# Three-row windowed cross-attention with squared-ReLU weights and a residual add

A Trainium2 kernel in raw Bass, and a series of changes to it. Each change is traced through the code, then its result is given.

Each token indexes a row of its batch's context and attends to that row and its two neighbours, with per-head squared-ReLU weights whose denominator is bounded from below. TensorE projects queries, keys and values from operands split into a high and a low part, gathers the window by multiplying `onehot` with a `table` built by DMA, and projects the result through `wo`; ScalarE and VectorE make most of the splits, and the copies, products and weights. GpSimd splits columns, weighs most value windows and adds most residual rows into `x_sb`, which SyncE stores. `path_flag` selects one of two programs on every engine: `NEAR`, when every index lies in block 0, builds the tables two batches ahead, and `ANY` builds ten blocks for each batch. Each engine runs eight batches of four tiles, and named semaphores with running counts order every shared buffer.

## The inputs

The reference program's inputs, by name, type and shape:

~~~text
x: float32 [8, 512, 256]
ctx_1024: float32 [8, 512, 256]
itok_BxS_0_255: int32 [8, 512]
L0_xattn_gamma_q: float32 [256]
L0_xattn_gamma_kv: float32 [256]
L0_xattn_Wq: float32 [256, 256]
L0_xattn_Wk: float32 [256, 256]
L0_xattn_Wv: float32 [256, 256]
L0_xattn_Wo: float32 [256, 256]
~~~

## The kernel

This version passes the check below.

~~~python
from contextlib import ExitStack
import concourse.bass as bass
from concourse import mybir
F32 = mybir.dt.float32
F32R = mybir.dt.float32r
I32 = mybir.dt.int32
ALU = mybir.AluOpType
ACT = mybir.ActivationFunctionType
AX = mybir.AxisListType
B, S, D, H = 8, 512, 256, 16
HD = D // H
P = 128
KC = D // P
TPB = S // P
NT = B * TPB
WIN = 3
BLK = 64
ROWS = BLK + WIN - 1
NBLK = S // BLK + 2
EPS_RMS = 1.1920929e-07
EPS_DEN = 1e-06
SQ_SCALE = (HD * EPS_DEN / D) ** 0.5
DEN_LEAST = HD * EPS_DEN * EPS_RMS
AHEAD = 2
LAG = TPB
WARM = 10
PARTS = ((0, 0), (1, 0), (0, 1))
class Path:
    def __init__(self, blocks, ahead):
        self.blocks = blocks
        self.ahead = ahead
    def units(self, b):
        if self.ahead:
            return [(b, b)]
        return [(b * len(self.blocks) + c, c) for c in range(len(self.blocks))]
NEAR = Path([0], True)
ANY = Path(list(range(-1, NBLK - 1)), False)
def is_first(n):
    return isinstance(n, int) and n == 0
def is_last(b):
    return isinstance(b, int) and b == B - 1
def makes_table(path, b):
    return path.ahead and not (isinstance(b, int) and b + AHEAD >= B)
def first_tile(b, i):
    return is_first(b) and i == 0
def wait_all(eng, *waits):
    for _, n in waits:
        if not isinstance(n, int):
            eng.compute_val(n)
    for sem, n in waits:
        eng.wait_ge(sem, n)
def over_batches(eng, body, alone=1):
    for b in range(alone):
        body(b)
    with eng.Fori(alone, B - AHEAD) as b:
        body(b)
    for b in range(B - AHEAD, B):
        body(b)
def window_attention(nc, x_rows, x_cols, ctx_rows, ctx_cols, idx_cols, idx_all, gammas, wq, wkv, wo, out):
    with ExitStack() as stack:
        def sb(name, shape, dt=F32):
            return stack.enter_context(nc.sbuf_tensor(name, shape, dt))
        def pb(name, shape):
            return stack.enter_context(nc.psum_tensor(name, shape, F32))
        def sem(name):
            return stack.enter_context(nc.semaphore(name))
        wo_raw = sb("wo_raw", [P, KC, D])
        wq_hl = sb("wq_hl", [P, 2, KC, D], F32R)
        wkv_hl = sb("wkv_hl", [P, 2, KC, 2 * D], F32R)
        wo_hl = sb("wo_hl", [P, 2, KC, D], F32R)
        gamma_sb = sb("gamma_sb", [P, 2, KC])
        gq_sb = gamma_sb[:, 0, :]
        gkv_sb = gamma_sb[:, 1, :]
        ident = sb("ident", [P, P])
        ones = sb("ones", [P, P])
        idx_sb = sb("idx_sb", [P, NT], I32)
        idx_max = sb("idx_max", [P, 1])
        idx_min = sb("idx_min", [P, 1])
        above = sb("above", [P, 1])
        outside = sb("outside", [P, 1])
        path_flag = sb("path_flag", [1, 1], I32)
        x_sb = sb("x_sb", [P, NT, D])
        xT = sb("xT", [P, TPB, KC, P])
        xT_hl = sb("xT_hl", [P, TPB, 2, KC, P], F32R)
        idx_bc = sb("idx_bc", [P, B, S], I32)
        row_i32 = sb("row_i32", [P, 1], I32)
        row_and = sb("row_and", [P, 1], I32)
        row_of = sb("row_of", [P, 1])
        minus_row = sb("minus_row", [P, 1])
        far = sb("far", [P, 2 * P])
        onehot = sb("onehot", [P, NBLK, P], F32R)
        cT = sb("cT", [P, NBLK, KC * ROWS])
        cT_hl = sb("cT_hl", [P, 2, KC, ROWS], F32R)
        c_rows = sb("c_rows", [ROWS, NBLK, D])
        c_sq = sb("c_sq", [ROWS, D])
        c_ss = sb("c_ss", [ROWS, NBLK])
        c_var = sb("c_var", [ROWS, NBLK])
        c_root = sb("c_root", [ROWS, NBLK])
        c_r0 = sb("c_r0", [ROWS, NBLK])
        c_r0sq = sb("c_r0sq", [ROWS, NBLK])
        c_vr = sb("c_vr", [ROWS, NBLK])
        c_fix = sb("c_fix", [ROWS, NBLK])
        c_rms = sb("c_rms", [ROWS, NBLK])
        kv_hi = sb("kv_hi", [ROWS, 2 * D], F32R)
        kv_lo = sb("kv_lo", [ROWS, 2 * D], F32R)
        table = sb("table", [P, max(B, NBLK), WIN, 2 * D], F32R)
        x_sq = sb("x_sq", [P, D])
        x_ss = sb("x_ss", [P, TPB])
        q_sb = sb("q_sb", [P, 2, D])
        prod = sb("prod", [P, 2, WIN * D])
        score = sb("score", [P, TPB, WIN * H])
        w_raw = sb("w_raw", [P, 2, WIN * H])
        den = sb("den", [P, 2, H])
        den_max = sb("den_max", [P, 2, H])
        den_inv = sb("den_inv", [P, 2, H])
        w_sb = sb("w_sb", [P, TPB, WIN * H])
        v_sb = sb("v_sb", [P, TPB, WIN * D])
        wq_raw = v_sb[:, TPB - 1, 0:KC * D].rearrange("p (k n) -> p k n", k=KC)
        wv = sb("wv", [P, 2, WIN * D])
        aT_hl = sb("aT_hl", [P, 2, 2, KC, P], F32R)
        o_sb = sb("o_sb", [P, TPB, D])
        wkv_raw = o_sb[:, :, :].rearrange("p t d -> p (t d)").rearrange("p (k n) -> p k n", k=KC)
        k_ps = pb("k_ps", [P, 2, 512])
        v_ps = pb("v_ps", [P, 2, 512])
        q_ps = pb("q_ps", [P, 512])
        a_ps = pb("a_ps", [P, 512])
        o_ps = pb("o_ps", [P, 512])
        kv_ps = pb("kv_ps", [P, 512])
        k_win = k_ps[:, :, :].rearrange("p a b -> p (a b)")
        v_win = v_ps[:, :, :].rearrange("p a b -> p (a b)")
        idx_here = sem("idx_here")
        wkv_here = sem("wkv_here")
        wq_here = sem("wq_here")
        wo_here = sem("wo_here")
        wkv_high = sem("wkv_high")
        wkv_split = sem("wkv_split")
        wq_high = sem("wq_high")
        wq_split = sem("wq_split")
        wo_high = sem("wo_high")
        wo_split = sem("wo_split")
        ones_ready = sem("ones_ready")
        ident_ready = sem("ident_ready")
        outside_step = sem("outside_step")
        outside_summed = sem("outside_summed")
        flag_ready = sem("flag_ready")
        row_step = sem("row_step")
        xT_loaded = [sem(f"xT_loaded{i}") for i in range(0, TPB, 2)]
        xT_high = sem("xT_high")
        xT_split = sem("xT_split")
        x_loaded = sem("x_loaded")
        idx_loaded = sem("idx_loaded")
        ctx_loaded = sem("ctx_loaded")
        ctx_squared = sem("ctx_squared")
        ctx_var = sem("ctx_var")
        ctx_root = sem("ctx_root")
        rms_step = sem("rms_step")
        ctx_rms = sem("ctx_rms")
        cT_high = sem("cT_high")
        cT_split = sem("cT_split")
        kv_ready = sem("kv_ready")
        hi_ready = sem("hi_ready")
        lo_ready = sem("lo_ready")
        table_loaded = sem("table_loaded")
        onehot_ready = sem("onehot_ready")
        far_ready = sem("far_ready")
        x_squared = sem("x_squared")
        q_ready = sem("q_ready")
        q_copied = sem("q_copied")
        k_ready = sem("k_ready")
        v_ready = sem("v_ready")
        v_copied = sem("v_copied")
        prod_ready = sem("prod_ready")
        score_ready = sem("score_ready")
        squared_ready = sem("squared_ready")
        den_step = sem("den_step")
        w_ready = sem("w_ready")
        wv_ready = sem("wv_ready")
        wv_here = sem("wv_here")
        aT_ready = sem("aT_ready")
        aT_high = sem("aT_high")
        aT_split = sem("aT_split")
        o_ready = sem("o_ready")
        o_copied = sem("o_copied")
        res_ready = sem("res_ready")
        end_ready = sem("end_ready")
        stored = sem("stored")
        idx_pairs = idx_bc[:, :, :].rearrange("p b (i t) -> p (b i) t", t=2 * P)
        idx_tiles = idx_bc[:, :, :].rearrange("p b (i t) -> p (b i) t", t=P)
        def weigh(engine, i):
            return engine.tensor_tensor(
                wv[:, i % 2, :].rearrange("p (a d) -> p a d", d=HD), v_sb[:, i, :].rearrange("p (a d) -> p a d", d=HD),
                w_sb[:, i, :].unsqueeze(2).to_broadcast([P, WIN * H, HD]), ALU.mult)
        def a_bank(t):
            return (a_ps, q_ps)[t % 2]
        def o_bank(t):
            return (o_ps, kv_ps)[t % 2]
        block = stack.enter_context(nc.Block())
        def either(eng, run):
            eng.wait_ge(flag_ready, 1)
            flag = eng.value_load(path_flag[0:1, 0:1], min_val=0, max_val=P)
            with eng.If(flag == 0):
                run(NEAR)
            with eng.Else():
                run(ANY)
        @block.sync
        def _(sp):
            def load_columns(b, i):
                sp.dma_start(xT[:, i:i + 2, :, :], x_cols[b, i // 2]).then_inc(xT_loaded[i // 2], 16)
            def load_tokens(b):
                if not is_first(b):
                    sp.wait_ge(x_loaded, b * 16)
                    sp.wait_ge(idx_loaded, b * 16)
                sp.dma_start(idx_bc[:, b, :], idx_cols[b].partition_broadcast(P)).then_inc(idx_loaded, 16)
                sp.dma_start(x_sb[:, :, :].rearrange("p (b i) d -> p b i d", i=TPB)[:, b, :, :],
                             x_rows[b]).then_inc(x_loaded, 16)
            sp.dma_start(idx_sb[:, :], idx_all).then_inc(idx_here, 16)
            sp.dma_start(gamma_sb[:, :, :], gammas).then_inc(wkv_here, 16)
            sp.dma_start(wkv_raw[:, :, :], wkv).then_inc(wkv_here, 16)
            sp.dma_start(cT[:, 0:1, :], ctx_cols[0:1, 1].rearrange("b p k r -> p b (k r)")).then_inc(ctx_loaded, 16)
            sp.dma_start(c_rows[:, 0:1, :], ctx_rows[0:1, 1].rearrange("b r d -> r b d")).then_inc(ctx_loaded, 16)
            sp.dma_start(wq_raw[:, :, :], wq).then_inc(wq_here, 16)
            load_columns(0, 0)
            load_tokens(0)
            sp.wait_ge(ctx_loaded, 32)
            sp.dma_start(cT[:, 1:B, :], ctx_cols[1:B, 1].rearrange("b p k r -> p b (k r)")).then_inc(ctx_loaded, 16)
            sp.dma_start(c_rows[:, 1:B, :], ctx_rows[1:B, 1].rearrange("b r d -> r b d")).then_inc(ctx_loaded, 16)
            load_columns(0, 2)
            sp.dma_start(wo_raw[:, :, :], wo).then_inc(wo_here, 16)
            def load_context(b):
                if not is_first(b):
                    sp.wait_ge(cT_split, b * NBLK)
                sp.wait_ge(ctx_loaded, (b + 2) * 32)
                sp.wait_ge(ctx_squared, b * NBLK) if not is_first(b) else None
                sp.dma_start(c_rows[:, :, :], ctx_rows[b].rearrange("c r d -> r c d")).then_inc(ctx_loaded, 16)
                sp.dma_start(cT[:, :, :], ctx_cols[b].rearrange("c p k r -> p c (k r)")).then_inc(ctx_loaded, 16)
            def place_table(u, slot, tiles=None):
                if tiles is None:
                    sp.wait_ge(hi_ready, u + 1)
                else:
                    wait_all(sp, (v_ready, tiles), (hi_ready, u + 1))
                dst = table[:, slot, :, :]
                for j in range(WIN):
                    sp.dma_start(dst[0:BLK, j, :].bitcast(F32), kv_hi[j:j + BLK, :].bitcast(F32)).then_inc(table_loaded, 16)
                sp.wait_ge(lo_ready, u + 1)
                for j in range(WIN):
                    sp.dma_start(dst[BLK:P, j, :].bitcast(F32), kv_lo[j:j + BLK, :].bitcast(F32)).then_inc(table_loaded, 16)
            def store(b, i):
                if is_last(b):
                    sp.wait_ge(end_ready, i + 2)
                else:
                    sp.wait_ge(res_ready, TPB * b + i + 2)
                rows = x_sb[:, :, :].rearrange("p (b i) d -> p b i d", i=TPB)
                sp.dma_start(out[b][:, i:i + 2, :], rows[:, b, i:i + 2, :]).then_inc(stored, 16)
            def run(path):
                if path.ahead:
                    place_table(0, 0)
                def body(b):
                    if not path.ahead:
                        load_context(b)
                        for u, slot in path.units(b):
                            place_table(u, slot, TPB * b if slot == 0 and not is_first(b) else None)
                    if path.ahead and not (is_first(b) or is_last(b)):
                        place_table(b + 1, b + 1)
                    for i in range(0, TPB, 2):
                        if not is_last(b):
                            sp.wait_ge(xT_split, TPB * b + i + 2)
                            load_columns(b + 1, i)
                        if i == 0 and not is_last(b):
                            load_tokens(b + 1)
                        if path.ahead and first_tile(b, i):
                            place_table(1, 1)
                    if not (isinstance(b, int) and b < 2):
                        store(b - 2, 0)
                        store(b - 2, 2)
                over_batches(sp, body, alone=2)
                for b in range(B - 2, B):
                    store(b, 0)
                    store(b, 2)
                sp.wait_ge(stored, 16 * 2 * B)
            either(sp, run)
        @block.gpsimd
        def _(pool):
            nc.gpsimd.memset(ones[:, :], 1.0).then_inc(ones_ready, 1)
            nc.gpsimd.iota(row_i32[:, :], pattern=[[0, 1]], base=0, channel_multiplier=1).then_inc(row_step, 1)
            pool.wait_ge(ones_ready, 1)
            nc.gpsimd.affine_select(out=ident[:, :], in_=ones[:, :], compare_op=ALU.is_equal, fill=0.0, base=0,
                                    pattern=[[-1, P]], channel_multiplier=1).then_inc(ident_ready, 1)
            def split_columns(t, i):
                pool.wait_ge(xT_high, t + 1)
                nc.gpsimd.tensor_tensor(xT_hl[:, i, 1, :, :], xT[:, i, :, :], xT_hl[:, i, 0, :, :].bitcast(F32),
                                        ALU.subtract).then_inc(xT_split, 1)
            def residual(t, i):
                pool.wait_ge(o_copied, t + 1)
                nc.gpsimd.tensor_tensor(x_sb[:, t, :], o_sb[:, i % TPB, :], x_sb[:, t, :], ALU.add).then_inc(res_ready, 1)
            def run(path):
                split_columns(0, 0)
                split_columns(1, 1)
                pool.wait_ge(wo_here, 16)
                nc.gpsimd.tensor_copy(wo_hl[:, 0, :, :], wo_raw[:, :, :]).then_inc(wo_high, 1)
                pool.wait_ge(wo_high, 1)
                nc.gpsimd.tensor_tensor(wo_hl[:, 1, :, :], wo_raw[:, :, :], wo_hl[:, 0, :, :].bitcast(F32),
                                        ALU.subtract).then_inc(wo_split, 1)
                for i in range(2, TPB):
                    split_columns(i, i)
                def body(b):
                    for i in range(TPB):
                        t = TPB * b + i
                        if not is_last(b):
                            split_columns(t + TPB, i)
                        if is_last(b) and i == 2:
                            continue
                        pool.wait_ge(w_ready, 2 * b + i // 2 + 1)
                        pool.wait_ge(v_copied, t + 1)
                        if not is_first(b) or i >= 2:
                            pool.wait_ge(aT_ready, t - 1)
                        weigh(nc.gpsimd, i).then_inc(wv_ready, 1)
                        if is_last(b) and i == 3:
                            residual(NT - LAG - 1, 3)
                        elif not is_first(b) or i == 3:
                            residual(t - 3, (i + 1) % TPB)
                over_batches(pool, body)
            either(pool, run)
        @block.scalar
        def _(act):
            act.wait_ge(ones_ready, 1)
            nc.scalar.activation(c_root[0:1, 0:1], ones[0:1, 0:1], ACT.Sqrt)
            def ctx_square(u, slot, loads):
                act.wait_ge(ctx_loaded, loads)
                if not is_first(u):
                    act.wait_ge(ctx_squared, u)
                nc.scalar.activation(c_sq[:, :], c_rows[:, slot, :], ACT.Square,
                                     accum_out=c_ss[:, :].unsqueeze(2)[:, slot, :]).then_inc(ctx_squared, 1)
            def ctx_sqrt(g, slots):
                act.wait_ge(ctx_var, g + 1)
                nc.scalar.activation(c_root[:, slots], c_var[:, slots], ACT.Sqrt).then_inc(ctx_root, 1)
            def ctx_high(u, slot):
                if isinstance(u, int) and u < 2:
                    act.wait_ge(ctx_loaded, 32 * (u + 1))
                if not is_first(u):
                    act.wait_ge(kv_ready, u)
                nc.scalar.activation(cT_hl[:, 0, :, :].rearrange("p k r -> p (k r)"), cT[:, slot, :],
                                     ACT.Copy).then_inc(cT_high, 1)
            def kv_high(g, u, slot):
                act.wait_ge(kv_ready, u + 1)
                act.wait_ge(ctx_rms, g + 1)
                if not is_first(u):
                    act.wait_ge(table_loaded, u * 32 * WIN)
                nc.scalar.activation(kv_hi[:, :], kv_ps[0:ROWS, :], ACT.Copy,
                                     scale=c_rms[:, :].unsqueeze(2)[:, slot, :]).then_inc(hi_ready, 1)
            def columns_high(t, i, loads):
                act.wait_ge(xT_loaded[i // 2], loads)
                nc.scalar.activation(xT_hl[:, i, 0, :, :], xT[:, i, :, :], ACT.Copy).then_inc(xT_high, 1)
            def index_distance(pair):
                if not is_first(pair):
                    act.wait_ge(onehot_ready, 2 * pair)
                nc.scalar.activation(far[:, :], idx_pairs[:, pair, :], ACT.Abs, bias=minus_row[:, :]).then_inc(far_ready, 1)
            def make_onehot(i):
                nc.scalar.activation(onehot[:, i:i + 2, :].rearrange("p i t -> p (i t)"), far[:, :], ACT.Relu, bias=1.0, scale=-1.0).then_inc(onehot_ready, 2)
            def attention_high(t, i, bank=a_ps):
                act.wait_ge(aT_ready, t + 1)
                nc.scalar.activation(aT_hl[:, i % 2, 0, :, :].rearrange("p k t -> p (k t)"), bank[:, 0:D],
                                     ACT.Copy).then_inc(aT_high, 1)
            def copy_out(t, i):
                act.wait_ge(o_ready, t + 1)
                nc.scalar.activation(o_sb[:, i % TPB, :], o_ps[:, 0:D], ACT.Copy).then_inc(o_copied, 1)
            def run(path):
                act.wait_ge(wkv_here, 32)
                for k in range(KC):
                    nc.scalar.activation(wkv_hl[:, 0, k, :], wkv_raw[:, k, :], ACT.Copy,
                                         scale=gkv_sb[:, k:k + 1]).then_inc(wkv_high, 1)
                    if path.ahead and k == 0:
                        ctx_square(0, 0, 32)
                if path.ahead:
                    ctx_high(0, 0)
                    ctx_sqrt(0, slice(0, 1))
                act.wait_ge(wq_here, 16)
                for k in range(KC):
                    last = nc.scalar.activation(wq_hl[:, 0, k, :], wq_raw[:, k, :], ACT.Copy, scale=gq_sb[:, k:k + 1])
                last.then_inc(wq_high, 1)
                columns_high(0, 0, 16)
                columns_high(1, 1, 16)
                if path.ahead:
                    act.wait_ge(row_step, 3)
                    act.wait_ge(idx_loaded, 16)
                    index_distance(0)
                    kv_high(0, 0, 0)
                    act.wait_ge(far_ready, 1)
                    make_onehot(0)
                if path.ahead:
                    ctx_high(1, 1)
                    for u in range(1, B):
                        ctx_square(u, u, 64)
                    ctx_sqrt(1, slice(1, B))
                def body(b):
                    if not path.ahead:
                        for u, slot in path.units(b):
                            ctx_square(u, slot, 32 * (b + 3))
                        ctx_sqrt(b, slice(0, NBLK))
                        for u, slot in path.units(b):
                            ctx_high(u, slot)
                            kv_high(b, u, slot)
                    for i in range(TPB):
                        t = TPB * b + i
                        if not is_first(b):
                            attention_high(t - LAG, i)
                        if makes_table(path, b) and i == 0:
                            ctx_high(b + AHEAD, b + AHEAD)
                        act.wait_ge(q_ready, t + 1)
                        if not is_first(b) or i >= 2:
                            act.wait_ge(prod_ready, t - 1)
                        nc.scalar.activation(q_sb[:, i % 2, :], q_ps[:, 0:D], ACT.Copy).then_inc(q_copied, 1)
                        if i < 2:
                            if not is_first(b):
                                act.wait_ge(q_ready, t - 1)
                            columns_high(t + 2, i + 2, 16 * (b + 1))
                        elif not is_last(b):
                            act.wait_ge(q_ready, t - 1)
                            columns_high(t + 2, i - 2, 16 * (b + 2))
                        if path.ahead and first_tile(b, i):
                            kv_high(1, 1, 1)
                        if makes_table(path, b) and i == 3:
                            kv_high(1, b + AHEAD, b + AHEAD)
                        if path.ahead and i % 2 == 0 and not (is_last(b) and i == 2):
                            if i == 2:
                                act.wait_ge(idx_loaded, 16 * (b + 2))
                            index_distance(2 * b + i // 2 + 1)
                        if path.ahead and i % 2 == 1 and not (is_last(b) and i == 3):
                            act.wait_ge(far_ready, 2 * b + i // 2 + 2)
                            if not first_tile(b, i - 1):
                                act.wait_ge(v_ready, t - 1)
                            make_onehot((i + 1) % TPB)
                        act.wait_ge(v_ready, t + 1)
                        if not is_first(b):
                            act.wait_ge(wv_ready, t - TPB + 1)
                        nc.scalar.activation(v_sb[:, i, :], v_win[:, 0:WIN * D], ACT.Copy).then_inc(v_copied, 1)
                        if i == 0:
                            act.wait_ge(x_loaded, 16 * (b + 1))
                        if not first_tile(b, i):
                            act.wait_ge(x_squared, t)
                        if not is_first(b):
                            act.wait_ge(w_ready, 2 * b + i // 2 - 1)
                        nc.scalar.activation(x_sq[:, :], x_sb[:, t, :], ACT.Square, scale=SQ_SCALE,
                                             accum_out=x_ss[:, i:i + 1]).then_inc(x_squared, 1)
                        if not is_first(b):
                            copy_out(t - LAG, i)
                over_batches(act, body)
                for t in range(NT - LAG, NT):
                    attention_high(t, t, a_bank(t))
            either(act, run)
        @block.vector
        def _(dve):
            dve.wait_ge(idx_here, 16)
            nc.vector.tensor_reduce(idx_max[:, :], idx_sb[:, :], AX.X, ALU.max)
            nc.vector.tensor_reduce(idx_min[:, :], idx_sb[:, :], AX.X, ALU.min).then_inc(outside_step, 1)
            dve.wait_ge(outside_step, 1)
            nc.vector.tensor_scalar(above[:, :], idx_max[:, :], float(BLK - 1), None, ALU.is_gt).then_inc(outside_step, 1)
            dve.wait_ge(outside_step, 2)
            nc.vector.scalar_tensor_tensor(outside[:, :], idx_min[:, :], 0.0, above[:, :], ALU.is_lt,
                                           ALU.max).then_inc(outside_step, 1)
            dve.wait_ge(row_step, 1)
            nc.vector.tensor_scalar(row_and[:, :], row_i32[:, :], BLK - 1, None, ALU.bitwise_and).then_inc(row_step, 1)
            dve.wait_ge(row_step, 2)
            nc.vector.tensor_copy(row_of[:, :], row_and[:, :])
            nc.vector.tensor_scalar(minus_row[:, :], row_and[:, :], -1.0, None, ALU.mult).then_inc(row_step, 1)
            dve.wait_ge(outside_summed, 1)
            nc.vector.tensor_copy(path_flag[0:1, 0:1], q_ps[0:1, 0:1]).then_inc(flag_ready, 1)
            dve.wait_ge(row_step, 3)
            def ctx_variance(g, slots, n):
                dve.wait_ge(ctx_squared, n)
                if not is_first(g):
                    dve.wait_ge(ctx_rms, g)
                nc.vector.tensor_scalar(c_var[:, slots], c_ss[:, slots], 1.0 / D, EPS_RMS, ALU.mult, ALU.add).then_inc(ctx_var, 1)
            def ctx_norms(g, slots):
                dve.wait_ge(ctx_root, g + 1)
                nc.vector.reciprocal(c_r0[:, slots], c_root[:, slots]).then_inc(rms_step, 1)
                dve.wait_ge(rms_step, 4 * g + 1)
                nc.vector.tensor_tensor(c_r0sq[:, slots], c_r0[:, slots], c_r0[:, slots], ALU.mult).then_inc(rms_step, 1)
                dve.wait_ge(rms_step, 4 * g + 2)
                nc.vector.tensor_tensor(c_vr[:, slots], c_r0sq[:, slots], c_var[:, slots], ALU.mult).then_inc(rms_step, 1)
                dve.wait_ge(rms_step, 4 * g + 3)
                nc.vector.tensor_scalar(c_fix[:, slots], c_vr[:, slots], -0.5, 1.5, ALU.mult, ALU.add).then_inc(rms_step, 1)
                dve.wait_ge(rms_step, 4 * g + 4)
                nc.vector.tensor_tensor(c_rms[:, slots], c_r0[:, slots], c_fix[:, slots], ALU.mult).then_inc(ctx_rms, 1)
            def ctx_low(u, slot):
                dve.wait_ge(cT_high, u + 1)
                nc.vector.tensor_tensor(cT_hl[:, 1, :, :].rearrange("p k r -> p (k r)"), cT[:, slot, :],
                                        cT_hl[:, 0, :, :].rearrange("p k r -> p (k r)").bitcast(F32),
                                        ALU.subtract).then_inc(cT_split, 1)
            def kv_low(u, slot):
                dve.wait_ge(hi_ready, u + 1)
                nc.vector.scalar_tensor_tensor(kv_lo[:, :], kv_ps[0:ROWS, :], c_rms[:, :].unsqueeze(2)[:, slot, :],
                                               kv_hi[:, :].bitcast(F32), ALU.mult, ALU.subtract).then_inc(lo_ready, 1)
            def make_onehots(path, t):
                if not is_first(t):
                    dve.wait_ge(v_ready, t)
                for c, blk in enumerate(path.blocks):
                    last = nc.vector.tensor_scalar(onehot[:, c, :], idx_tiles[:, t, :], float(BLK * blk), row_of[:, :],
                                                   ALU.subtract, ALU.is_equal)
                last.then_inc(onehot_ready, 1)
            def attention_low(t, i, bank=a_ps):
                dve.wait_ge(aT_high, t + 1)
                nc.vector.tensor_tensor(aT_hl[:, i % 2, 1, :, :].rearrange("p k t -> p (k t)"), bank[:, 0:D],
                                        aT_hl[:, i % 2, 0, :, :].rearrange("p k t -> p (k t)").bitcast(F32),
                                        ALU.subtract).then_inc(aT_split, 1)
            def residual(t):
                dve.wait_ge(o_ready, t + 1)
                nc.vector.tensor_tensor(x_sb[:, t, :], o_bank(t)[:, 0:D], x_sb[:, t, :], ALU.add).then_inc(end_ready, 1)
            def weights(b, i):
                pair = 2 * b + i // 2 - 1
                t = TPB * b + i
                at = (i - 2) % TPB
                both = slice(at, at + 2)
                def square():
                    dve.wait_ge(score_ready, t)
                    nc.vector.scalar_tensor_tensor(w_raw[:, :, :], score[:, both, :], 0.0, score[:, both, :],
                                                   ALU.max, ALU.mult).then_inc(squared_ready, 1)
                def sums():
                    dve.wait_ge(squared_ready, pair + 1)
                    nc.vector.tensor_reduce(den[:, :, :], w_raw[:, :, :].rearrange("p t (j h) -> p t h j", j=WIN),
                                            AX.X, ALU.add).then_inc(den_step, 1)
                def bound():
                    dve.wait_ge(den_step, 3 * pair + 1)
                    dve.wait_ge(x_squared, t)
                    nc.vector.scalar_tensor_tensor(den_max[:, :, :], x_ss[:, both].unsqueeze(2).to_broadcast([P, 2, H]),
                                                   DEN_LEAST, den[:, :, :], ALU.add, ALU.max).then_inc(den_step, 1)
                def invert():
                    dve.wait_ge(den_step, 3 * pair + 2)
                    nc.vector.reciprocal(den_inv[:, :, :], den_max[:, :, :]).then_inc(den_step, 1)
                def normalize():
                    dve.wait_ge(den_step, 3 * pair + 3)
                    nc.vector.tensor_tensor(
                        w_sb[:, both, :].rearrange("p t (j h) -> p t j h", j=WIN),
                        w_raw[:, :, :].rearrange("p t (j h) -> p t j h", j=WIN),
                        den_inv[:, :, :].unsqueeze(2).to_broadcast([P, 2, WIN, H]), ALU.mult).then_inc(w_ready, 1)
                return square, sums, bound, invert, normalize
            def run(path):
                for k in range(KC):
                    dve.wait_ge(wkv_high, k + 1)
                    nc.vector.scalar_tensor_tensor(wkv_hl[:, 1, k, :], wkv_raw[:, k, :], gkv_sb[:, k:k + 1],
                                                   wkv_hl[:, 0, k, :].bitcast(F32), ALU.mult,
                                                   ALU.subtract).then_inc(wkv_split, 1)
                    if path.ahead and k == 0:
                        ctx_variance(0, slice(0, 1), 1)
                if path.ahead:
                    ctx_low(0, 0)
                    ctx_norms(0, slice(0, 1))
                dve.wait_ge(wq_high, 1)
                for k in range(KC):
                    last = nc.vector.scalar_tensor_tensor(wq_hl[:, 1, k, :], wq_raw[:, k, :], gq_sb[:, k:k + 1],
                                                          wq_hl[:, 0, k, :].bitcast(F32), ALU.mult, ALU.subtract)
                last.then_inc(wq_split, 1)
                if path.ahead:
                    kv_low(0, 0)
                    ctx_low(1, 1)
                    ctx_variance(1, slice(1, B), B)
                    ctx_norms(1, slice(1, B))
                def body(b):
                    if not path.ahead:
                        ctx_variance(b, slice(0, NBLK), NBLK * (b + 1))
                        ctx_norms(b, slice(0, NBLK))
                        for u, slot in path.units(b):
                            ctx_low(u, slot)
                            kv_low(u, slot)
                        dve.wait_ge(idx_loaded, 16 * (b + 1))
                    for i in range(TPB):
                        t = TPB * b + i
                        steps = [lambda: None] * 5
                        if i % 2 == 0 and (not is_first(b) or i > 0):
                            steps = weights(b, i)
                        steps[0]()
                        if not is_first(b):
                            attention_low(t - LAG, i)
                        steps[1]()
                        if not path.ahead:
                            make_onehots(path, t)
                        steps[2]()
                        if makes_table(path, b) and i == 0:
                            ctx_low(b + AHEAD, b + AHEAD)
                        steps[3]()
                        dve.wait_ge(q_copied, t + 1)
                        dve.wait_ge(k_ready, t + 1)
                        nc.vector.tensor_tensor(
                            prod[:, i % 2, :].rearrange("p (j d) -> p j d", j=WIN),
                            k_win[:, 0:WIN * D].rearrange("p (j d) -> p j d", j=WIN),
                            q_sb[:, i % 2, :].unsqueeze(1).to_broadcast([P, WIN, D]), ALU.mult).then_inc(prod_ready, 1)
                        steps[4]()
                        if path.ahead and first_tile(b, i):
                            kv_low(1, 1)
                        if makes_table(path, b) and i == 3:
                            kv_low(b + AHEAD, b + AHEAD)
                        dve.wait_ge(prod_ready, t + 1)
                        nc.vector.tensor_reduce(score[:, i, :], prod[:, i % 2, :].rearrange("p (a d) -> p a d", d=HD),
                                                AX.X, ALU.add).then_inc(score_ready, 1)
                over_batches(dve, body)
                square, sums, bound, invert, normalize = weights(B, 0)
                square()
                attention_low(NT - 4, 0, a_bank(NT - 4))
                sums()
                bound()
                invert()
                normalize()
                dve.wait_ge(w_ready, 2 * B)
                dve.wait_ge(v_copied, NT - 1)
                weigh(nc.vector, TPB - 2).then_inc(wv_here, 1)
                attention_low(NT - 3, 1, a_bank(NT - 3))
                residual(NT - 4)
                attention_low(NT - 2, 2, a_bank(NT - 2))
                residual(NT - 3)
                attention_low(NT - 1, 3, a_bank(NT - 1))
                residual(NT - 2)
                residual(NT - 1)
            either(dve, run)
        @block.tensor
        def _(pe):
            pe.wait_ge(ones_ready, 1)
            pe.wait_ge(outside_step, 3)
            nc.tensor.matmul(q_ps[0:1, 0:1], outside[:, :], ones[:, 0:1], start=True, stop=True).then_inc(outside_summed, 1)
            def warm(n, to):
                for _ in range(n):
                    nc.tensor.matmul(to[:, 0:P], ones[:, :], ones[:, :], start=True, stop=True)
            warm(WARM, kv_ps)
            def project(to, columns, weights_hl, which=range(len(PARTS))):
                for n in which:
                    x, y = PARTS[n]
                    for k in range(KC):
                        last = nc.tensor.matmul(to, columns[:, x, k, :], weights_hl[:, y, k, :],
                                                start=(n == 0 and k == 0), stop=(n == len(PARTS) - 1 and k == KC - 1))
                return last
            def kv_products(b, i):
                return [[], [0], [1, 2], []][i] if is_first(b) else [[0], [1], [2], []][i]
            def kv_project(u, which=range(len(PARTS))):
                if 0 in which:
                    pe.wait_ge(cT_split, u + 1)
                    if not is_first(u):
                        pe.wait_ge(lo_ready, u)
                last = project(kv_ps[0:ROWS, :], cT_hl, wkv_hl, which)
                if len(PARTS) - 1 in which:
                    last.then_inc(kv_ready, 1)
            def gather(path, b, i, to, at, done):
                n = len(path.blocks)
                for j in range(WIN):
                    for c in range(n):
                        last = nc.tensor.matmul(to[:, j * D:(j + 1) * D], onehot[:, i if path.ahead else c, :],
                                                table[:, b if path.ahead else c, j, at:at + D],
                                                start=(c == 0), stop=(c == n - 1))
                last.then_inc(done, 1)
            def transpose_sum(t, i, to=a_ps):
                if isinstance(t, int) and t == NT - 2:
                    pe.wait_ge(wv_here, 1)
                elif isinstance(t, int) and t == NT - 1:
                    pe.wait_ge(wv_ready, NT - 1)
                else:
                    pe.wait_ge(wv_ready, t + 1)
                for k in range(KC):
                    for j in range(WIN):
                        last = nc.tensor.matmul(to[:, k * P:(k + 1) * P], wv[:, i % 2, j * D + k * P:j * D + (k + 1) * P],
                                                ident[:, :], start=(j == 0), stop=(j == WIN - 1), is_transpose=True)
                last.then_inc(aT_ready, 1)
            def project_out(t, i, to=o_ps):
                pe.wait_ge(aT_split, t + 1)
                if isinstance(t, int) and t >= NT - LAG + 2:
                    pe.wait_ge(end_ready, t - (NT - LAG + 1))
                project(to[:, 0:D], aT_hl[:, i % 2], wo_hl).then_inc(o_ready, 1)
            def run(path):
                if path.ahead:
                    kv_project(0, [0, 1])
                pe.wait_ge(wkv_split, KC)
                if path.ahead:
                    kv_project(0, [2])
                pe.wait_ge(wq_split, 1)
                def body(b):
                    if not path.ahead:
                        for u, _ in path.units(b):
                            kv_project(u)
                    for i in range(TPB):
                        t = TPB * b + i
                        if not is_first(b):
                            transpose_sum(t - LAG, i)
                        pe.wait_ge(xT_split, t + 1)
                        if not first_tile(b, i):
                            pe.wait_ge(q_copied, t)
                        project(q_ps[:, 0:D], xT_hl[:, i], wq_hl).then_inc(q_ready, 1)
                        if path.ahead and first_tile(b, i):
                            kv_project(1)
                            warm(WARM, v_win)
                        if i == 0:
                            pe.wait_ge(table_loaded, 32 * WIN * len(path.blocks) * (b + 1))
                        pe.wait_ge(onehot_ready, t + 1)
                        if not first_tile(b, i):
                            pe.wait_ge(prod_ready, t)
                        gather(path, b, i, k_win, 0, k_ready)
                        if not first_tile(b, i):
                            pe.wait_ge(v_copied, t)
                        gather(path, b, i, v_win, D, v_ready)
                        if not is_first(b):
                            project_out(t - LAG, i)
                        if makes_table(path, b) and kv_products(b, i):
                            kv_project(b + AHEAD, kv_products(b, i))
                    if is_first(b):
                        pe.wait_ge(wo_split, 1)
                pe.wait_ge(ident_ready, 1)
                over_batches(pe, body)
                pe.wait_ge(q_copied, NT)
                transpose_sum(NT - LAG, 0)
                for t in range(NT - LAG, NT):
                    if t + 1 < NT:
                        transpose_sum(t + 1, t + 1, a_bank(t + 1))
                    project_out(t, t, o_bank(t))
            either(pe, run)
def kernel(x, ctx_1024, itok_BxS_0_255, L0_xattn_gamma_q, L0_xattn_gamma_kv, L0_xattn_Wq, L0_xattn_Wk, L0_xattn_Wv,
           L0_xattn_Wo):
    import numpy as np
    import concourse.bacc as bacc
    from concourse.bass_utils import run_bass_kernel_spmd
    x, ctx, idx = np.asarray(x), np.asarray(ctx_1024), np.asarray(itok_BxS_0_255)
    wq, wk, wv, wo = (np.asarray(w) for w in (L0_xattn_Wq, L0_xattn_Wk, L0_xattn_Wv, L0_xattn_Wo))
    gq, gkv = np.asarray(L0_xattn_gamma_q), np.asarray(L0_xattn_gamma_kv)
    def chunked(a):
        return np.ascontiguousarray(a.reshape(KC, P, -1).transpose(1, 0, 2))
    x_rows = x.reshape(B, P, TPB, D)
    x_cols = x_rows.reshape(B, P, TPB // 2, 2, KC, P).transpose(0, 2, 5, 3, 4, 1)
    idx_cols = idx.reshape(B, P, TPB).transpose(0, 2, 1).reshape(B, S)
    pad = np.zeros((B, BLK + 1, D), ctx.dtype)
    padded = np.concatenate([pad, ctx, pad], axis=1)
    blocks = np.stack([padded[:, c * BLK:c * BLK + ROWS] for c in range(NBLK)], axis=1)
    ctx_cols = blocks.reshape(B, NBLK, ROWS, KC, P).transpose(0, 1, 4, 3, 2)
    arrays = {
        "x_rows": x_rows, "x_cols": x_cols, "ctx_rows": blocks, "ctx_cols": ctx_cols, "idx_cols": idx_cols,
        "idx_all": idx.reshape(P, NT), "gammas": np.stack([gq, gkv]).reshape(2, KC, P).transpose(2, 0, 1),
        "wq": chunked(wq.T), "wkv": chunked(np.concatenate([wk.T, wv.T], axis=1)), "wo": chunked(wo.T),
    }
    arrays = {n: np.ascontiguousarray(a) for n, a in arrays.items()}
    nc = bacc.Bacc("TRN2", target_bir_lowering=False, num_devices=1)
    aps = {n: nc.dram_tensor(n, a.shape, mybir.dt.from_np(a.dtype), kind="ExternalInput").ap() for n, a in arrays.items()}
    out = nc.dram_tensor("out", (B, P, TPB, D), F32, kind="ExternalOutput").ap()
    window_attention(nc, **aps, out=out)
    r = run_bass_kernel_spmd(nc, [arrays], core_ids=[0])
    return r.results[0]["out"].reshape(B, S, D)
~~~

## The check

Each version is built for the chip and then run in the instruction-level simulator with its race detector on. The run must end, and the outputs must be finite and agree with the reference within bounds. A version can fail by a data race (a PSUM bank conflict among them), a semaphore race, a deadlock, NaN or inf, wrong values, a read of memory that it has not written, or a refusal by the build. The simulator fills memory that was never written with NaN and refuses most reads of bytes that still belong to an earlier tile.

## Change 1, to the kernel above

~~~diff
--- before.py
+++ after.py
@@ -64,6 +64,7 @@
             return stack.enter_context(nc.psum_tensor(name, shape, F32))
         def sem(name):
             return stack.enter_context(nc.semaphore(name))
+        wkv_raw = sb("wkv_raw", [P, KC, 2 * D])
         wo_raw = sb("wo_raw", [P, KC, D])
         wq_hl = sb("wq_hl", [P, 2, KC, D], F32R)
         wkv_hl = sb("wkv_hl", [P, 2, KC, 2 * D], F32R)
~~~

The change allocates an additional SBUF tensor named wkv_raw, of shape [P, KC, 2 * D], and keeps the later line that binds wkv_raw to a view of o_sb. Two things are to be checked: whether the SBUF tensors together still fit in the usable bytes of a partition, and whether every use of wkv_raw, in the load and in the splits, refers to the same bytes.

The tensors of the starting code take 208,836 bytes of a partition, among them `table` with 61,440, `x_sb` with 32,768 and `idx_bc` with 16,384. The new `[P, KC, 2 * D]` tensor adds 4,096, which makes 212,932. The Trainium skill's SBUF page leaves 224 KiB less 16 KiB of DMA scratch, about 208 KiB. Space is taken in 32-byte units: nine 4-byte tensors such as `idx_max` lose 28 each, eight 40-byte ones such as `c_ss` lose 24 each, and `gamma_sb` and `x_ss` lose 16 each, 476 in all. The total is at least 213,408, over by more than 400. `o_sb = sb("o_sb", [P, TPB, D])` is allocated last: at least 209,312 bytes stand before it, at most about 3,700 remain, and it asks for 4,096.

The later line `wkv_raw = o_sb[:, :, :]...` rebinds the Python name before any instruction uses it. The load on SyncE and both splits therefore mean the bytes of `o_sb`, so the uses agree. The new tensor only occupies space, and the build stops at `o_sb`.

Verdict: the build refuses it.

Result: the version was refused by the build.

~~~text
AssertionError: ran out of SBUF while allocating tensor o_sb (dt.float32[128, 4, 256]); need 4096B, have 3520B (base=225824, top=229344)
  line 737, in kernel: window_attention(nc, **aps, out=out)
  line 122, in window_attention: o_sb = sb("o_sb", [P, TPB, D])
  line 62, in sb: return stack.enter_context(nc.sbuf_tensor(name, shape, dt))
~~~

## Change 2, to the kernel above

~~~diff
--- before.py
+++ after.py
@@ -64,6 +64,7 @@
             return stack.enter_context(nc.psum_tensor(name, shape, F32))
         def sem(name):
             return stack.enter_context(nc.semaphore(name))
+        wkv_raw = sb("wkv_raw", [P, KC, 2 * D])
         wo_raw = sb("wo_raw", [P, KC, D])
         wq_hl = sb("wq_hl", [P, 2, KC, D], F32R)
         wkv_hl = sb("wkv_hl", [P, 2, KC, 2 * D], F32R)
@@ -87,7 +88,7 @@
         row_and = sb("row_and", [P, 1], I32)
         row_of = sb("row_of", [P, 1])
         minus_row = sb("minus_row", [P, 1])
-        far = sb("far", [P, 2 * P])
+        far = sb("far", [P, 2, P])
         onehot = sb("onehot", [P, NBLK, P], F32R)
         cT = sb("cT", [P, NBLK, KC * ROWS])
         cT_hl = sb("cT_hl", [P, 2, KC, ROWS], F32R)
@@ -119,7 +120,6 @@
         wv = sb("wv", [P, 2, WIN * D])
         aT_hl = sb("aT_hl", [P, 2, 2, KC, P], F32R)
         o_sb = sb("o_sb", [P, TPB, D])
-        wkv_raw = o_sb[:, :, :].rearrange("p t d -> p (t d)").rearrange("p (k n) -> p k n", k=KC)
         k_ps = pb("k_ps", [P, 2, 512])
         v_ps = pb("v_ps", [P, 2, 512])
         q_ps = pb("q_ps", [P, 512])
@@ -184,7 +184,6 @@
         res_ready = sem("res_ready")
         end_ready = sem("end_ready")
         stored = sem("stored")
-        idx_pairs = idx_bc[:, :, :].rearrange("p b (i t) -> p (b i) t", t=2 * P)
         idx_tiles = idx_bc[:, :, :].rearrange("p b (i t) -> p (b i) t", t=P)
         def weigh(engine, i):
             return engine.tensor_tensor(
@@ -350,12 +349,10 @@
             def columns_high(t, i, loads):
                 act.wait_ge(xT_loaded[i // 2], loads)
                 nc.scalar.activation(xT_hl[:, i, 0, :, :], xT[:, i, :, :], ACT.Copy).then_inc(xT_high, 1)
-            def index_distance(pair):
-                if not is_first(pair):
-                    act.wait_ge(onehot_ready, 2 * pair)
-                nc.scalar.activation(far[:, :], idx_pairs[:, pair, :], ACT.Abs, bias=minus_row[:, :]).then_inc(far_ready, 1)
-            def make_onehot(i):
-                nc.scalar.activation(onehot[:, i:i + 2, :].rearrange("p i t -> p (i t)"), far[:, :], ACT.Relu, bias=1.0, scale=-1.0).then_inc(onehot_ready, 2)
+            def index_distance(t):
+                nc.scalar.activation(far[:, :, :], idx_tiles[:, t:t + 2, :], ACT.Abs, bias=minus_row[:, :]).then_inc(far_ready, 1)
+            def make_onehot(t, i):
+                nc.scalar.activation(onehot[:, i:i + 2, :], far[:, :, :], ACT.Relu, bias=1.0, scale=-1.0).then_inc(onehot_ready, 2)
             def attention_high(t, i, bank=a_ps):
                 act.wait_ge(aT_ready, t + 1)
                 nc.scalar.activation(aT_hl[:, i % 2, 0, :, :].rearrange("p k t -> p (k t)"), bank[:, 0:D],
@@ -385,7 +382,7 @@
                     index_distance(0)
                     kv_high(0, 0, 0)
                     act.wait_ge(far_ready, 1)
-                    make_onehot(0)
+                    make_onehot(0, 0)
                 if path.ahead:
                     ctx_high(1, 1)
                     for u in range(1, B):
@@ -423,12 +420,12 @@
                         if path.ahead and i % 2 == 0 and not (is_last(b) and i == 2):
                             if i == 2:
                                 act.wait_ge(idx_loaded, 16 * (b + 2))
-                            index_distance(2 * b + i // 2 + 1)
+                            index_distance(t + 2)
                         if path.ahead and i % 2 == 1 and not (is_last(b) and i == 3):
                             act.wait_ge(far_ready, 2 * b + i // 2 + 2)
                             if not first_tile(b, i - 1):
                                 act.wait_ge(v_ready, t - 1)
-                            make_onehot((i + 1) % TPB)
+                            make_onehot(t + 1, (i + 1) % TPB)
                         act.wait_ge(v_ready, t + 1)
                         if not is_first(b):
                             act.wait_ge(wv_ready, t - TPB + 1)
~~~

The change gives wkv_raw its own SBUF tensor, makes far three-dimensional, indexes index_distance by tile through idx_tiles, and drops its wait on onehot_ready. Two things are to be checked: whether all SBUF tensors, with wkv_raw no longer sharing o_sb, fit in a partition, and whether each index_distance write of far is ordered after the make_onehot read of the previous pair.

`wkv_raw` becomes a tensor of 2 × 512 × 4 = 4,096 bytes per partition, and `far` as `[P, 2, P]` stays at 1,024. The other tensors keep their sizes, so the plain sum goes from 208,836 to 212,932 bytes. The Trainium skill's SBUF page gives about 208 KiB usable. Rounding to 32-byte units adds 252 for nine 4-byte tensors, 192 for eight 40-byte ones and 32 for `gamma_sb` and `x_ss`, which makes at least 213,408. `o_sb`, the last SBUF tensor, needs 4,096 bytes where at most about 3,700 are left, so its allocation fails.

`far` has one buffer. In batch 0 `make_onehot(2, 2)` reads it at i == 1 and `index_distance(4)` writes it at i == 2. ScalarE's waits between them reach back, through `q_ready` 3 and PE's wait on `q_copied` 2, to the `q_sb` copy of tile 1, which issues before that read. The write is thus unordered in the simulator. This second fault needs a running program; allocation happens while the kernel is built, so the refusal at `o_sb` comes first.

Verdict: the build refuses it.

Result: the version was refused by the build.

~~~text
AssertionError: ran out of SBUF while allocating tensor o_sb (dt.float32[128, 4, 256]); need 4096B, have 3520B (base=225824, top=229344)
  line 733, in kernel: window_attention(nc, **aps, out=out)
  line 122, in window_attention: o_sb = sb("o_sb", [P, TPB, D])
  line 62, in sb: return stack.enter_context(nc.sbuf_tensor(name, shape, dt))
~~~

## Change 3, to the kernel above

~~~diff
--- before.py
+++ after.py
@@ -23,7 +23,7 @@
 DEN_LEAST = HD * EPS_DEN * EPS_RMS
 AHEAD = 2
 LAG = TPB
-WARM = 10
+WARM, WARM_NEXT = 10, 6
 PARTS = ((0, 0), (1, 0), (0, 1))
 class Path:
     def __init__(self, blocks, ahead):
@@ -149,6 +149,7 @@
         xT_split = sem("xT_split")
         x_loaded = sem("x_loaded")
         idx_loaded = sem("idx_loaded")
+        ctx_first = sem("ctx_first")
         ctx_loaded = sem("ctx_loaded")
         ctx_squared = sem("ctx_squared")
         ctx_var = sem("ctx_var")
@@ -216,20 +217,21 @@
             sp.dma_start(idx_sb[:, :], idx_all).then_inc(idx_here, 16)
             sp.dma_start(gamma_sb[:, :, :], gammas).then_inc(wkv_here, 16)
             sp.dma_start(wkv_raw[:, :, :], wkv).then_inc(wkv_here, 16)
-            sp.dma_start(cT[:, 0:1, :], ctx_cols[0:1, 1].rearrange("b p k r -> p b (k r)")).then_inc(ctx_loaded, 16)
-            sp.dma_start(c_rows[:, 0:1, :], ctx_rows[0:1, 1].rearrange("b r d -> r b d")).then_inc(ctx_loaded, 16)
+            sp.dma_start(cT[:, 0:1, :], ctx_cols[0:1, 1].rearrange("b p k r -> p b (k r)")).then_inc(ctx_first, 16)
+            sp.dma_start(c_rows[:, 0:1, :], ctx_rows[0:1, 1].rearrange("b r d -> r b d")).then_inc(ctx_first, 16)
             sp.dma_start(wq_raw[:, :, :], wq).then_inc(wq_here, 16)
             load_columns(0, 0)
+            sp.dma_start(cT[:, 1:B, :], ctx_cols[1:B, 1].rearrange("b p k r -> p b (k r)")).then_inc(ctx_loaded, 16)
             load_tokens(0)
-            sp.wait_ge(ctx_loaded, 32)
-            sp.dma_start(cT[:, 1:B, :], ctx_cols[1:B, 1].rearrange("b p k r -> p b (k r)")).then_inc(ctx_loaded, 16)
             sp.dma_start(c_rows[:, 1:B, :], ctx_rows[1:B, 1].rearrange("b r d -> r b d")).then_inc(ctx_loaded, 16)
             load_columns(0, 2)
             sp.dma_start(wo_raw[:, :, :], wo).then_inc(wo_here, 16)
             def load_context(b):
                 if not is_first(b):
                     sp.wait_ge(cT_split, b * NBLK)
-                sp.wait_ge(ctx_loaded, (b + 2) * 32)
+                sp.wait_ge(ctx_loaded, (b + 1) * 32)
+                if is_first(b):
+                    sp.wait_ge(ctx_first, 32)
                 sp.wait_ge(ctx_squared, b * NBLK) if not is_first(b) else None
                 sp.dma_start(c_rows[:, :, :], ctx_rows[b].rearrange("c r d -> r c d")).then_inc(ctx_loaded, 16)
                 sp.dma_start(cT[:, :, :], ctx_cols[b].rearrange("c p k r -> p c (k r)")).then_inc(ctx_loaded, 16)
@@ -324,8 +326,8 @@
         def _(act):
             act.wait_ge(ones_ready, 1)
             nc.scalar.activation(c_root[0:1, 0:1], ones[0:1, 0:1], ACT.Sqrt)
-            def ctx_square(u, slot, loads):
-                act.wait_ge(ctx_loaded, loads)
+            def ctx_square(u, slot, loaded, loads):
+                act.wait_ge(loaded, loads)
                 if not is_first(u):
                     act.wait_ge(ctx_squared, u)
                 nc.scalar.activation(c_sq[:, :], c_rows[:, slot, :], ACT.Square,
@@ -334,8 +336,10 @@
                 act.wait_ge(ctx_var, g + 1)
                 nc.scalar.activation(c_root[:, slots], c_var[:, slots], ACT.Sqrt).then_inc(ctx_root, 1)
             def ctx_high(u, slot):
-                if isinstance(u, int) and u < 2:
-                    act.wait_ge(ctx_loaded, 32 * (u + 1))
+                if is_first(u):
+                    act.wait_ge(ctx_first, 32)
+                if is_first(u - 1):
+                    act.wait_ge(ctx_loaded, 32)
                 if not is_first(u):
                     act.wait_ge(kv_ready, u)
                 nc.scalar.activation(cT_hl[:, 0, :, :].rearrange("p k r -> p (k r)"), cT[:, slot, :],
@@ -369,7 +373,7 @@
                     nc.scalar.activation(wkv_hl[:, 0, k, :], wkv_raw[:, k, :], ACT.Copy,
                                          scale=gkv_sb[:, k:k + 1]).then_inc(wkv_high, 1)
                     if path.ahead and k == 0:
-                        ctx_square(0, 0, 32)
+                        ctx_square(0, 0, ctx_first, 32)
                 if path.ahead:
                     ctx_high(0, 0)
                     ctx_sqrt(0, slice(0, 1))
@@ -380,21 +384,21 @@
                 columns_high(0, 0, 16)
                 columns_high(1, 1, 16)
                 if path.ahead:
+                    kv_high(0, 0, 0)
                     act.wait_ge(row_step, 3)
                     act.wait_ge(idx_loaded, 16)
                     index_distance(0)
-                    kv_high(0, 0, 0)
                     act.wait_ge(far_ready, 1)
                     make_onehot(0)
                 if path.ahead:
                     ctx_high(1, 1)
                     for u in range(1, B):
-                        ctx_square(u, u, 64)
+                        ctx_square(u, u, ctx_loaded, 32)
                     ctx_sqrt(1, slice(1, B))
                 def body(b):
                     if not path.ahead:
                         for u, slot in path.units(b):
-                            ctx_square(u, slot, 32 * (b + 3))
+                            ctx_square(u, slot, ctx_loaded, 32 * (b + 2))
                         ctx_sqrt(b, slice(0, NBLK))
                         for u, slot in path.units(b):
                             ctx_high(u, slot)
@@ -682,7 +686,7 @@
                         project(q_ps[:, 0:D], xT_hl[:, i], wq_hl).then_inc(q_ready, 1)
                         if path.ahead and first_tile(b, i):
                             kv_project(1)
-                            warm(WARM, v_win)
+                            warm(WARM_NEXT, v_win)
                         if i == 0:
                             pe.wait_ge(table_loaded, 32 * WIN * len(path.blocks) * (b + 1))
                         pe.wait_ge(onehot_ready, t + 1)
~~~

The change counts the first context loads on a new semaphore ctx_first, reorders startup loads, moves kv_high(0, 0, 0) ahead of index_distance(0), and shortens the second warm-up. Two things are to be checked: whether the waits on ctx_first and ctx_loaded cover every load of cT and c_rows on both paths, and whether kv_ready and ctx_rms can reach kv_high's counts without later ScalarE work.

`ctx_first` gets 16 from the `cT` load and 16 from the `c_rows` load of slot 0; `ctx_loaded` gets 32 from slots 1 to 7. On `NEAR`, `ctx_square(0, 0, ctx_first, 32)` and `ctx_high(0, 0)` wait for the full 32 of the first pair, and `ctx_high(1, 1)` and the squares of units 1 to 7 for the full 32 of the second. On `ANY`, `load_context(0)` waits for both before overwriting. Each batch adds 32, so 32 * (b + 2) stands after batch b's loads, the count `ctx_square` names, and (b + 1) * 32 stands before them. Every load is covered.

`kv_high(0, 0, 0)` needs `kv_ready` 1 and `ctx_rms` 1. The first comes from `kv_project(0, ...)`, fed by `cT_split` 1 and `wkv_split` 2, which follow `ctx_high(0, 0)` and the `wkv_hl` copies. The second follows `ctx_square` and `ctx_sqrt` of group 0. ScalarE issues all of these earlier, so neither count waits on `index_distance(0)`. The six warm-up products land in `v_win`, where each gather opens with `start=(c == 0)`.

Verdict: it passes the check.

Result: the version passed the check.
